# A change to a kernel

A Trainium2 kernel in raw Bass. Each change is traced through the code before it is run; then its result is given, and at the end why.

## The inputs

From the reference program:

~~~python
kernel_name = 'mk_cond_seq_d1_seqx_r4_61c717'
~~~

The reference program's inputs, by name, type and shape:

~~~text
x: float32 [128, 64, 256]
cond_2048: float32 [128, 512]
mask_BxSx1_fk1: float32 [128, 64, 1]
L0_cond_ln_w: float32 [256]
L0_cond_ln_b: float32 [256]
L0_cond_Wq: float32 [256, 256]
L0_cond_bq: float32 [256]
L0_cond_Wk: float32 [256, 256]
L0_cond_bk: float32 [256]
L0_cond_Wv: float32 [256, 256]
L0_cond_bv: float32 [256]
L0_cond_W_emb: float32 [512, 512]
L0_cond_b_emb: float32 [512]
L0_cond_ln2_w: float32 [256]
L0_cond_ln2_b: float32 [256]
L0_cond_W_out: float32 [256, 256]
L0_cond_b_out: float32 [256]
~~~

## The kernel

This version passes the check below. Parts that the changes do not touch are left out, as marked.

~~~python
import numpy as np
import concourse.bass as bass
from concourse import mybir
from contextlib import ExitStack
def build_layer(nc, x, cond_t, columns_in, b_qvk, mask_rows, wq, wk, wv, w_emb, w_out, b_out, out):
    fp32 = mybir.dt.float32
    f32r = mybir.dt.float32r
    ALU = mybir.AluOpType
    ACT = mybir.ActivationFunctionType
    AX = mybir.AxisListType
    P = 128
    ROWS, D = x.shape
    BATCH, SEQ = mask_rows.shape
    HEADS = 8
    DH = D // HEADS
# ... lines 16 to 23 stand in the diff
    AW = DH + 1
    EPS = 1e-5
    ctx = ExitStack()
    with ctx:
        def sb(name, shape, dt=fp32):
# ... lines 29 to 35 stand in the diff
        w_k_lo = sb("w_k_lo", [P, C, D], f32r)
        w_o_hi = sb("w_o_hi", [P, C, D], f32r)
        w_o_lo = sb("w_o_lo", [P, C, D], f32r)
        bo_all = sb("bo_all", [P, D])
        ident = sb("ident", [P, P])
# ... lines 41 to 47 stand in the diff
        lnw, lnb, ln2w, ln2b = (small[:, n * C:n * C + C] for n in range(4))
        b_e = small[:, 4 * C:6 * C]
        mask_c = small[:, 6 * C:]
        emb = sb("emb", [P, 2 * C, BATCH])
        brow = sb("brow", [1, 3 * D])
# ... lines 53 to 60 stand in the diff
        xhat = sb("xhat", [P, 2, T, D])
        xt_hi = sb("xt_hi", [P, C, GT], f32r)
        xt_lo = sb("xt_lo", [P, C, GT], f32r)
        kmax = sb("kmax", [P, C, GB])
        k_t = sb("k_t", [P, 2, C, GT])
        qmax = sb("qmax", [P, T, HEADS])
        q_s = sb("q_s", [P, 2, T, D])
        v_s = sb("v_s", [P, 2, T, HEADS, AW])
        e_k = sb("e_k", [P, T, D])
        kv = sb("kv", [P, GB, C, AW])
        rk = sb("rk", [P, 2, GB // 2, C])
        q_t = sb("q_t", [P, C, GT])
        rq = sb("rq", [P, T * C, HC])
        y_s = sb("y_s", [P, T, D])
        ystat = sb("ystat", [P, T, 6])
        ymv = sb("ymv", [P, T, 2])
        yr = sb("yr", [P, 4, T])
        z_s = sb("z_s", [P, C, GT])
        th = sb("th", [P, C, GT])
        h_s = sb("h_s", [P, C, GT])
        h_hi = sb("h_hi", [P, C, GT], f32r)
        h_lo = sb("h_lo", [P, C, GT], f32r)
        w_qv = q_t
        w_o = y_s[:, 0:C, :]
        w_k = y_s[:, C:2 * C, :]
        w_e = [z_s, h_s]
        cond = th[:, 0, :].rearrange("p (c b) -> p c b", c=EC)
        tanh_c = th[:, 1, :].rearrange("p (c b) -> p c b", c=EC)
        def bank(name):
            return ctx.enter_context(nc.psum_tensor(name, [P, 512], fp32))
        by = ctx.enter_context(nc.psum_tensor("by", [P, HC, 512], fp32))
        be = [by[:, 0, :], by[:, 1, :]]
        bt = [by[:, 2, :], by[:, 3, :]]
        bk_ = [bank("bk0"), bank("bk1")]
# ... lines 95 to 98 left out
        mask_in = sem("mask_in")
# ... lines 100 to 106 left out
        pick_d = sem("pick_d")
        sel_d = sem("sel_d")
        x_in = [sem("x_in0"), sem("x_in1")]
        stored = sem("stored")
# ... lines 111 to 118 left out
        n_ready = sem("n_ready")
# ... lines 120 to 122 left out
        xstat_d = sem("xstat_d")
        xmv_d = sem("xmv_d")
        xr_d = sem("xr_d")
        xhat_d = sem("xhat_d")
        xt_d = sem("xt_d")
        hi_d = sem("hi_d")
        lo_d = sem("lo_d")
        k_d = sem("k_d")
        kmax_d = sem("kmax_d")
        ksub_d = sem("ksub_d")
        kexp_d = sem("kexp_d")
        qv_d = sem("qv_d")
        v_d = sem("v_d")
        qmax_d = sem("qmax_d")
        qsub_d = sem("qsub_d")
        qexp_d = sem("qexp_d")
        ekt_d = sem("ekt_d")
        ek_d = sem("ek_d")
        att_d = sem("att_d")
        rk_d = sem("rk_d")
        kv_d = sem("kv_d")
        eqt_d = sem("eqt_d")
        qt_d = sem("qt_d")
        y_d = sem("y_d")
        rq_d = sem("rq_d")
        ys_d = sem("ys_d")
        ystat_d = sem("ystat_d")
        ymv_d = sem("ymv_d")
        yve_d = sem("yve_d")
        yr_d = sem("yr_d")
        yhat_d = sem("yhat_d")
# ... lines 154 to 156 left out
        th_d = sem("th_d")
        h_d = sem("h_d")
        hhi_d = sem("hhi_d")
        hlo_d = sem("hlo_d")
        xb_d = sem("xb_d")
        o_d = sem("o_d")
        res_d = sem("res_d")
        block = ctx.enter_context(nc.Block())
        def wait(eng, s, n):
            if isinstance(n, int) and n <= 0:
                return
            eng.wait_ge(s, n)
        def wait_apart(eng, s, n):
            wait(eng, s, n)
            if not isinstance(n, int):
                eng.nop(nofuse=True)
        def steps(eng, body, after_first=None):
            def at(i):
                body(i, i % 2, i + 1 < G, 0 <= i < G, 0 <= i - 1 < G, 0 <= i - 2 < G)
            at(-1)
            if after_first:
# ... lines 178 to 209 stand in the diff
            sp.dma_start(w_qv[:, :, D:2 * D], wv.rearrange("(c p) n -> p c n", p=P)).then_inc(wqv_in, 16)
            sp.dma_start(w_o, w_out.rearrange("(c p) n -> p c n", p=P)).then_inc(wo_in, 16)
# ... lines 212 to 233 stand in the diff
            pool.memset(neg_half[:, :], -0.5).then_inc(pool_init, 1)
            pool.wait_ge(id_zero, 1)
            pool.affine_select(out=ident[:, :], in_=ident[:, :], compare_op=ALU.not_equal, fill=1.0, base=0,
                               pattern=[[-1, P]], channel_multiplier=1).then_inc(pool_init, 1)
# ... lines 238 to 250 stand in the diff
                    if isinstance(g, int) and g == 0:
                        pool.wait_ge(mod_ready, C)
                    for c in range(C):
                        wait(pool, zs_d, 2 * g + c + 1)
                        shift(nc.gpsimd, g, c).then_inc(z_d, 1)
                if N:
# ... lines 257 to 303 stand in the diff
                              .rearrange("(c p) n -> p c n", p=P)).then_inc(we_in, 16)
# ... lines 305 to 352 stand in the diff
                        for j in range(2 * C):
                            nc.scalar.activation(emb[:, j, :], be[1][:, j * BATCH:(j + 1) * BATCH], ACT.Identity,
                                                 scale=0.5, bias=b_e[:, j:j + 1]).then_inc(emb_out, 1)
                    v_tile(i, par, 0)
                    v_tile(i, par, 1)
                if O:
# ... lines 359 to 382 stand in the diff
            steps(act, body)
        @block.vector
        def _(dve):
            done = [0]
            def link(ins):
                done[0] += 1
                ins.then_inc(setup_v, 1)
                dve.wait_ge(setup_v, done[0])
            def x_stats(g, parity):
# ... lines 392 to 402 stand in the diff
                link(nc.vector.tensor_tensor(lnb, lnb, lnw, ALU.subtract))
                link(nc.vector.memset(fold[:, :, :], 1.0))
                for c in range(C):
# ... lines 406 to 417 stand in the diff
                nc.vector.tensor_tensor(lo[:, :, :], w, hi[:, :, :].bitcast(fp32),
                                        ALU.subtract).then_inc(weights_ready, 1)
            def weights_k():
                dve.wait_ge(wk_in, 16)
                dve.wait_ge(beta_done, 1)
                for c in range(C):
                    last = nc.vector.scalar_tensor_tensor(w_k[:, c, :], w_k[:, c, :], lnw[:, c:c + 1],
                                                          bk_[0][:, 0:D], ALU.mult, ALU.add)
                link(last)
                split(w_k, w_k_hi, w_k_lo)
                dve.wait_ge(tanh_c_ready, 1)
                nc.vector.scalar_tensor_tensor(tanh_c[:, :, :], tanh_c[:, :, :], 1.0, cond[:, :, :],
                                               ALU.add, ALU.mult).then_inc(silu_c_ready, 1)
            def weights_qv():
                dve.wait_ge(wqv_in, 32)
                dve.wait_ge(beta_done, 2)
                for c in range(C):
                    last = nc.vector.scalar_tensor_tensor(w_qv[:, c, :], w_qv[:, c, :], lnw[:, c:c + 1],
                                                          bv_[0][:, :], ALU.mult, ALU.add)
                link(last)
                split(w_qv[:, :, :], w_qv_hi, w_qv_lo)
            def weights_o():
                dve.wait_ge(wo_in, 16)
                link(nc.vector.tensor_scalar(w_o, w_o, 0.5, None, ALU.mult))
                split(w_o, w_o_hi, w_o_lo)
            def modulation():
                dve.wait_ge(emb_out, 2 * C)
                link(nc.vector.tensor_scalar(emb[:, 0:C, :], emb[:, 0:C, :], 1.0, None, ALU.add))
                for c in range(C):
                    nc.vector.tensor_scalar(mod_scale[:, c, :], emb[:, c, :], ln2w[:, c:c + 1], None,
                                            ALU.mult)
                    nc.vector.scalar_tensor_tensor(mod_shift[:, c, :], emb[:, c, :], ln2b[:, c:c + 1],
                                                   emb[:, C + c, :], ALU.mult, ALU.add).then_inc(mod_ready, 1)
            def weights_k_o():
                weights_k()
                weights_o()
# ... lines 454 to 486 stand in the diff
                for c in range(C):
# ... lines 488 to 500 stand in the diff
                if N:
                    x_stats(i + 1, 1 - par)
                if B:
# ... lines 504 to 571 stand in the diff
        @block.tensor
        def _(pe):
            def mm(dst, lhsT, rhs, start, stop):
                return nc.tensor.matmul(dst, lhsT, rhs, start=start, stop=stop)
            def beta(dst, w, b0, n):
                for c in range(C):
                    mm(dst[:, 0:n], fold[:, c, :], w[:, c, :], c == 0, False)
                mm(dst[:, 0:n], inv_row[:, :], brow[:, b0:b0 + n], False, True).then_inc(beta_done, 1)
# ... lines 580 to 583 left out
            beta(bk_[0], w_k, 2 * D, D)
            pe.wait_ge(wqv_in, 32)
            beta(bv_[0], w_qv, 0, 2 * D)
            def emb_products():
                pe.wait_ge(silu_c_ready, 1)
                pe.wait_ge(we_in, 32)
                for j in range(2 * C):
                    for c in range(EC):
                        last = mm(be[1][:, j * BATCH:(j + 1) * BATCH], w_e[c // 2][:, c % 2, j * P:(j + 1) * P],
                                  tanh_c[:, c, :], c == 0, c == EC - 1)
# ... lines 594 to 601 stand in the diff
                parts = [(xt_hi, w_qv_hi), (xt_hi, w_qv_lo), (xt_lo, w_qv_hi)]
                for n, (a, w) in enumerate(parts):
                    for c in range(C):
                        last = mm(bqv[t][:, :], a[:, c, tok], w[:, c, :], n + c == 0,
                                  n == len(parts) - 1 and c == C - 1)
                last.then_inc(qv_d, 1)
            def exp_k_transposed(g, par):
                if isinstance(g, int) and g == 0:
# ... lines 610 to 628 stand in the diff
            def body(i, par, N, F, B, O):
# ... lines 630 to 638 stand in the diff
                if B:
                    exp_k_transposed(i - 1, par)
# ... lines 641 to 678 stand in the diff
                            col = (t * C + c) * AW
                            for h in range(HC):
                                ch = c * P + h * DH
                                last = mm(be[e][h * DH:h * DH + DH, col:col + AW], e_k[rows, t, ch:ch + DH],
                                          v_s[rows, 1 - par, t, c * HC + h, :], True, True)
                    last.then_inc(att_d, 1)
                if F:
                    if isinstance(i, int) and i == 0:
                        emb_products()
                        pe.wait_ge(weights_ready, 3)
                    qv_tile(i, 0)
                    qv_tile(i, 1)
                if B:
# ... lines 692 to 698 stand in the diff
                            for h in range(HC):
                                rows = slice(h * DH, h * DH + DH)
                                last = mm(by[e * SEQ:e * SEQ + SEQ, h, col:col + AW],
# ... lines 702 to 716 stand in the diff
                            for c in range(C):
                                mm(dst, h_hi[:, c, tok], w_o_hi[:, c, :], c == 0, False)
                                mm(dst, h_hi[:, c, tok], w_o_lo[:, c, :], False, False)
                            if t == 0:
                                wait(pe, hlo_d, 2 * g + 2)
                            for c in range(C):
                                last = mm(dst, h_lo[:, c, tok], w_o_hi[:, c, :], False, c == C - 1)
                        last.then_inc(o_d, 1)
            steps(pe, body)
_ARGS = ["x", "cond_t", "columns_in", "b_qvk", "mask_rows", "wq", "wk", "wv", "w_emb", "w_out", "b_out"]
def kernel(x, cond_2048, mask_BxSx1_fk1, L0_cond_ln_w, L0_cond_ln_b, L0_cond_Wq, L0_cond_bq, L0_cond_Wk, L0_cond_bk,
# ... lines 728 to 732 left out
    P = 128
    def columns(v):
        return np.ascontiguousarray(np.asarray(v).reshape(-1, P).T)
    mask = np.asarray(mask_BxSx1_fk1)
    vectors = [L0_cond_ln_w, L0_cond_ln_b, L0_cond_ln2_w, L0_cond_ln2_b, L0_cond_b_emb, mask.reshape(-1)]
    arrays = [np.asarray(x).reshape(b * s, d), np.ascontiguousarray(np.asarray(cond_2048).T),
              np.concatenate([columns(v) for v in vectors], axis=1),
# ... lines 740 to 751 left out
~~~

## The check

Each version is built for the chip and then run in the instruction-level simulator with its race detector on. The run must end, and the outputs must be finite and agree with the reference within bounds. A version can fail by a data race, a semaphore race, a deadlock, NaN or inf, wrong values, a read of memory that it has not written, or a refusal by the build. The simulator fills memory that was never written with NaN and refuses most reads of bytes that still belong to an earlier tile. The race detector takes semaphore waits and drains, with what follows from them, as order. Queue order serves between TensorE's matmuls and transposes, except in the row-tile case below; on another engine it does not order a compute instruction's write after an earlier compute instruction's read, whatever the distance. It also counts as data races, when nothing orders them, two engines on one PSUM bank and 32-partition quadrant, reads included; two matmuls from different row tiles of one tiling mode into one bank and quadrant; and two Pool instructions in which different Q7 cores both read or both write the same 16 partitions, the cores being counted from each operand's start partition. A wait on an engine's compute instruction covers its earlier compute instructions. Most reads of SBUF or PSUM bytes last written under another tensor's name are refused, padding included.

## Change 1, to the kernel above

~~~diff
--- before.py
+++ after.py
@@ -16,8 +16,11 @@
     C = D // P
     HC = HEADS // C
     GT = 512
-    G = ROWS // GT
     T = GT // P
+    TILES = [4] * 15 + [2, 2]
+    G = len(TILES)
+    R = ROWS // GT
+    LOOP = 5
     GB = GT // SEQ
     E = cond_t.shape[0]
     EC = E // P
@@ -29,7 +32,7 @@
             return ctx.enter_context(nc.sbuf_tensor(name, shape, dt))
         def sem(name):
             return ctx.enter_context(nc.semaphore(name))
-        x_all = sb("x_all", [P, G, T * D])
+        x_all = sb("x_all", [P, ROWS // P, D])
         w_qv_hi = sb("w_qv_hi", [P, C, 2 * D], f32r)
         w_qv_lo = sb("w_qv_lo", [P, C, 2 * D], f32r)
         w_k_hi = sb("w_k_hi", [P, C, D], f32r)
@@ -41,7 +44,7 @@
         mod_scale = sb("mod_scale", [P, C, BATCH])
         mod_shift = sb("mod_shift", [P, C, BATCH])
         n_all = sb("n_all", [P, GT], f32r)
-        pick = sb("pick", [P, G])
+        pick = sb("pick", [P, R])
         sel = sb("sel", [P, 2, P], f32r)
         neg_half = sb("neg_half", [P, T])
         small = sb("small", [P, 6 * C + ROWS // P])
@@ -53,8 +56,8 @@
         fold = sb("fold", [P, C, P])
         inv_row = sb("inv_row", [1, P])
         mask_r = sb("mask_r", [P, GT])
-        n_hi = n_all[0:G, :]
-        n_lo = n_all[32:32 + G, :]
+        n_hi = n_all[0:R, :]
+        n_lo = n_all[32:32 + R, :]
         xstat = sb("xstat", [P, T, 6])
         xmv = sb("xmv", [P, T, 2])
         xr = sb("xr", [P, 4, T])
@@ -178,32 +181,45 @@
                 after_first()
             for i in (0, 1, 2):
                 at(i)
-            with eng.Fori(1, G // 2 - 1) as turn:
+            with eng.Fori(1, LOOP + 1) as turn:
                 body(2 * turn + 1, 1, True, True, True, True)
                 body(2 * turn + 2, 0, True, True, True, True)
-            for i in range(G - 1, G + 2):
+            for i in range(2 * LOOP + 3, G + 2):
                 at(i)
         def last_step(i):
             return isinstance(i, int) and i == G + 1
         def last_y(i):
             return isinstance(i, int) and i == G
         def shift(eng, g, c):
-            z = z_s[:, c, :].rearrange("p (b s) -> p b s", s=SEQ)
-            return eng.tensor_tensor(z, z, mod_shift[:, c, span(g, GB)].unsqueeze(2).broadcast_to([P, GB, SEQ]),
+            n = size(g) * P
+            z = z_s[:, c, 0:n].rearrange("p (b s) -> p b s", s=SEQ)
+            return eng.tensor_tensor(z, z, mod_shift[:, c, batches(g)].unsqueeze(2).broadcast_to([P, n // SEQ, SEQ]),
                                      ALU.add)
-        def h_low(eng, c):
-            return eng.tensor_tensor(h_lo[:, c, :], h_s[:, c, :], h_hi[:, c, :].bitcast(fp32), ALU.subtract)
-        x_h = x.rearrange("(g t p) d -> g p t d", t=T, p=P)
-        o_h = out.rearrange("(g t p) d -> g p t d", t=T, p=P)
-        def group_of(tensor, g):
-            return tensor[:, g:g + 1, :] if isinstance(g, int) else tensor[:, bass.ds(g, 1), :]
-        def span(g, n):
-            return slice(g * n, g * n + n) if isinstance(g, int) else bass.ds(g * n, n)
+        def h_low(eng, g, c):
+            n = size(g) * P
+            return eng.tensor_tensor(h_lo[:, c, 0:n], h_s[:, c, 0:n], h_hi[:, c, 0:n].bitcast(fp32), ALU.subtract)
+        x_h = x.rearrange("(n p) d -> p n d", p=P)
+        o_h = out.rearrange("(n p) d -> p n d", p=P)
+        def tile0(g):
+            return sum(TILES[0:max(g, 0)]) if isinstance(g, int) else g * T
+        def pairs(g):
+            return tile0(g) // 2 if isinstance(g, int) else g * 2
+        def size(g):
+            return TILES[g] if isinstance(g, int) else T
+        def cut(first, n):
+            return slice(first, first + n) if isinstance(first, int) else bass.ds(first, n)
+        def x_of(g):
+            return x_all[:, cut(tile0(g), size(g)), :]
+        def x_tile(g, t):
+            return x_all[:, cut(tile0(g) + t, 1), :].rearrange("p n d -> p (n d)")
+        def batches(g):
+            return cut(tile0(g) * 2, size(g) * 2)
+        def last_pair(g, e):
+            return pairs(g) + (min(e, size(g) // 2 - 1) if isinstance(g, int) else e) + 1
         @block.sync
         def _(sp):
             def load_x(g, parity):
-                sp.dma_start(group_of(x_all, g).rearrange("p g (t d) -> p (g t) d", t=T),
-                             x_h[span(g, 1)].rearrange("g p t d -> p (g t) d")).then_inc(x_in[parity], 16)
+                sp.dma_start(x_of(g), x_h[:, cut(tile0(g), size(g)), :]).then_inc(x_in[parity], 16)
             sp.dma_start(w_k, wk.rearrange("(c p) n -> p c n", p=P)).then_inc(wk_in, 16)
             load_x(0, 0)
             sp.dma_start(w_qv[:, :, 0:D], wq.rearrange("(c p) n -> p c n", p=P)).then_inc(wqv_in, 16)
@@ -212,22 +228,21 @@
             load_x(1, 1)
             sp.dma_start(bo_all[:, :], b_out[None, :].broadcast_to([P, D])).then_inc(bo_in, 16)
             def store(g):
-                wait(sp, res_d, 2 * g + 2)
-                sp.dma_start(o_h[span(g, 1)].rearrange("g p t d -> p (g t) d"),
-                             group_of(x_all, g).rearrange("p g (t d) -> p (g t) d", t=T)).then_inc(stored, 16)
+                wait(sp, res_d, pairs(g + 1))
+                sp.dma_start(o_h[:, cut(tile0(g), size(g)), :], x_of(g)).then_inc(stored, 16)
             def body(i, par, N, F, B, O):
                 if N and not (isinstance(i, int) and i < 1):
-                    wait(sp, xstat_d, 4 * i)
+                    wait(sp, xstat_d, tile0(i))
                     load_x(i + 1, 1 - par)
                 if O and not (isinstance(i, int) and i < 3):
                     store(i - 3)
             steps(sp, body)
-            for e in range(2):
-                sp.wait_ge(res_d, 2 * (G - 1) + e + 1)
-                sp.dma_start(o_h[G - 1][:, 2 * e:2 * e + 2, :],
-                             x_all[:, G - 1, 2 * e * D:(2 * e + 2) * D].rearrange("p (t d) -> p t d", d=D)
-                             ).then_inc(stored, 16)
-            sp.wait_ge(stored, 16 * (G + 1))
+            last = tile0(G - 1)
+            for e in range(size(G - 1) // 2):
+                sp.wait_ge(res_d, pairs(G - 1) + e + 1)
+                sp.dma_start(o_h[:, last + 2 * e:last + 2 * e + 2, :],
+                             x_all[:, last + 2 * e:last + 2 * e + 2, :]).then_inc(stored, 16)
+            sp.wait_ge(stored, 16 * (G - 1 + size(G - 1) // 2))
         @block.gpsimd
         def _(pool):
             pool.memset(ident[:, :], 0.0).then_inc(id_zero, 1)
@@ -238,13 +253,13 @@
             pool.memset(inv_row[:, :], 1.0 / D).then_inc(pool_init, 1)
             pool.memset(n_all[:, :].bitcast(fp32), 0.0).then_inc(n_zero, 1)
             pool.wait_ge(pool_init, 2)
-            nc.gpsimd.tensor_tensor(pick[:, :], ident[:, 0:G], ident[:, 32:32 + G], ALU.add).then_inc(pick_d, 1)
+            nc.gpsimd.tensor_tensor(pick[:, :], ident[:, 0:R], ident[:, 32:32 + R], ALU.add).then_inc(pick_d, 1)
             pool.wait_ge(pick_d, 1)
             pool.memset(v_s[:, :, :, :, DH:AW], 1.0).then_inc(pool_init, 1)
             def select(g, parity):
                 wait(pool, k_d, 2 * g - 2)
                 nc.gpsimd.tensor_copy(sel[:, parity, :],
-                                      pick[:, span(g, 1)].broadcast_to([P, P])).then_inc(sel_d, 1)
+                                      pick[:, cut(tile0(g) // T if isinstance(g, int) else g, 1)].broadcast_to([P, P])).then_inc(sel_d, 1)
             def body(i, par, N, F, B, O):
                 if O and not last_step(i):
                     g = i - 2
@@ -257,47 +272,49 @@
                     g = i + 1
                     if isinstance(g, int) and g == 0:
                         pool.wait_ge(pool_init, 1)
-                    wait(pool, xhat_d, 4 * g)
-                    wait_apart(pool, xmv_d, 4 * g + 4)
-                    nc.gpsimd.tensor_scalar(xr[:, 0, :], xmv[:, :, 1], 1.0, EPS, ALU.mult, ALU.add).then_inc(xr_d, 1)
+                    wait(pool, xhat_d, tile0(g))
+                    wait_apart(pool, xmv_d, tile0(g + 1))
+                    n = size(g)
+                    nc.gpsimd.tensor_scalar(xr[:, 0, 0:n], xmv[:, 0:n, 1], 1.0, EPS, ALU.mult, ALU.add).then_inc(xr_d, 1)
                     wait(pool, xr_d, 4 * g + 1)
-                    nc.gpsimd.tensor_tensor(xr[:, 1, :], xr[:, 0, :], neg_half[:, :], ALU.pow).then_inc(xr_d, 1)
+                    nc.gpsimd.tensor_tensor(xr[:, 1, 0:n], xr[:, 0, 0:n], neg_half[:, 0:n], ALU.pow).then_inc(xr_d, 1)
                     wait(pool, xr_d, 4 * g + 2)
-                    nc.gpsimd.tensor_tensor(xr[:, 2, :], xmv[:, :, 0], xr[:, 1, :], ALU.mult).then_inc(xr_d, 1)
+                    nc.gpsimd.tensor_tensor(xr[:, 2, 0:n], xmv[:, 0:n, 0], xr[:, 1, 0:n], ALU.mult).then_inc(xr_d, 1)
                     wait_apart(pool, xr_d, 4 * g + 3)
-                    nc.gpsimd.tensor_scalar(xr[:, 3, :], xr[:, 2, :], -1.0, 1.0, ALU.mult, ALU.add).then_inc(xr_d, 1)
+                    nc.gpsimd.tensor_scalar(xr[:, 3, 0:n], xr[:, 2, 0:n], -1.0, 1.0, ALU.mult, ALU.add).then_inc(xr_d, 1)
                     select(g, 1 - par)
                 if O and not last_step(i):
                     g = i - 2
                     for c in range(C):
                         wait(pool, hhi_d, 2 * g + c + 1)
-                        wait(pool, o_d, 2 * g)
-                        h_low(nc.gpsimd, c).then_inc(hlo_d, 1)
-                if B:
-                    g = i - 1
-                    wait(pool, yhat_d, 4 * g)
+                        wait(pool, o_d, pairs(g))
+                        h_low(nc.gpsimd, g, c).then_inc(hlo_d, 1)
+                if B:
+                    g = i - 1
+                    n = size(g)
+                    wait(pool, yhat_d, tile0(g))
                     wait(pool, yve_d, 2 * g + 2)
-                    nc.gpsimd.tensor_tensor(yr[:, 1, :], yr[:, 0, :], neg_half[:, :], ALU.pow).then_inc(yr_d, 1)
+                    nc.gpsimd.tensor_tensor(yr[:, 1, 0:n], yr[:, 0, 0:n], neg_half[:, 0:n], ALU.pow).then_inc(yr_d, 1)
                     wait(pool, yr_d, 2 * g + 1)
-                    nc.gpsimd.tensor_tensor(yr[:, 3, :], yr[:, 2, :], yr[:, 1, :], ALU.mult).then_inc(yr_d, 1)
+                    nc.gpsimd.tensor_tensor(yr[:, 3, 0:n], yr[:, 2, 0:n], yr[:, 1, 0:n], ALU.mult).then_inc(yr_d, 1)
                     wait_apart(pool, yr_d, 2 * g + 2)
-                    for t in range(T) if not last_y(i) else (0, 1):
+                    for t in range(n // 2 if last_y(i) else n):
                         nc.gpsimd.tensor_scalar(y_s[:, t, :], y_s[:, t, :], yr[:, 1, t:t + 1], yr[:, 3, t:t + 1],
                                                 ALU.mult, ALU.add).then_inc(yhat_d, 1)
                 if F:
                     g = i
                     if isinstance(g, int) and g == 0:
                         pool.wait_ge(bo_in, 16)
-                    wait(pool, xhat_d, 4 * g + 4)
-                    xg = group_of(x_all, g).rearrange("p g (t d) -> p (g t) d", t=T)
-                    nc.gpsimd.tensor_tensor(xg, xg, bo_all[:, :].unsqueeze(1).broadcast_to([P, T, D]),
+                    wait(pool, xhat_d, tile0(g + 1))
+                    nc.gpsimd.tensor_tensor(x_of(g), x_of(g),
+                                            bo_all[:, :].unsqueeze(1).broadcast_to([P, size(g), D]),
                                             ALU.add).then_inc(xb_d, 1)
             steps(pool, body)
         @block.scalar
         def _(act):
             act.dma_start(small[:, :], columns_in).then_inc(small_in, 16)
             act.dma_start(brow[:, :], b_qvk[None, :]).then_inc(brow_in, 16)
-            act.dma_start(mask_r[0:G, :], mask_rows.rearrange("(g b) s -> g (b s)", b=GB)).then_inc(mask_in, 16)
+            act.dma_start(mask_r[0:R, :], mask_rows.rearrange("(g b) s -> g (b s)", b=GB)).then_inc(mask_in, 16)
             act.dma_start(cond[:, :, :], cond_t.rearrange("(c p) b -> p c b", p=P)).then_inc(cond_in, 16)
             for n in range(2):
                 act.dma_start(w_e[n][:, :, :], w_emb[n * 2 * P:(n + 1) * 2 * P, :]
@@ -305,48 +322,48 @@
             act.wait_ge(cond_in, 16)
             nc.scalar.activation(tanh_c[:, :, :], cond[:, :, :], ACT.Tanh, scale=0.5).then_inc(tanh_c_ready, 1)
             def v_tile(i, par, t):
-                wait(act, qv_d, 4 * i + t + 1)
+                wait(act, qv_d, tile0(i) + t + 1)
                 if t == 0:
                     wait(act, att_d, i - 1)
                 nc.scalar.activation(v_s[:, par, t, :, 0:DH],
                                      bqv[t][:, D:2 * D].rearrange("p (h d) -> p h d", d=DH), ACT.Copy,
-                                     scale=mask_c[:, i * T + t:i * T + t + 1] if isinstance(i, int)
-                                     else mask_c[:, bass.ds(i * T + t, 1)]).then_inc(v_d, 1)
+                                     scale=mask_c[:, cut(tile0(i) + t, 1)]).then_inc(v_d, 1)
             def body(i, par, N, F, B, O):
                 if F:
                     for c in range(C):
                         wait(act, xt_d, 2 * i + c + 1)
-                        wait(act, qv_d, 4 * i)
-                        nc.scalar.activation(xt_hi[:, c, :], bt[c][:, :], ACT.Copy).then_inc(hi_d, 1)
-                if B:
-                    g = i - 1
-                    for e in range(2):
-                        wait(act, ekt_d, 2 * g + e + 1)
+                        wait(act, qv_d, tile0(i))
+                        nc.scalar.activation(xt_hi[:, c, 0:size(i) * P], bt[c][:, 0:size(i) * P], ACT.Copy).then_inc(hi_d, 1)
+                if B:
+                    g = i - 1
+                    for e in range(size(g) // 2):
+                        wait(act, ekt_d, pairs(g) + e + 1)
                         wait(act, att_d, g)
                         nc.scalar.activation(e_k[:, 2 * e:2 * e + 2, :].rearrange("p t d -> p (t d)"), be[e][:, :],
                                              ACT.Copy).then_inc(ek_d, 1)
                 if B:
                     g = i - 1
-                    for e in range(2):
-                        wait(act, qsub_d, 4 * g + 2 * e + 2)
+                    for e in range(size(g) // 2):
+                        wait(act, qsub_d, tile0(g) + 2 * e + 2)
                         q2 = q_s[:, 1 - par, 2 * e:2 * e + 2, :].rearrange("p t d -> p (t d)")
                         nc.scalar.activation(q2, q2, ACT.Exp).then_inc(qexp_d, 1)
                 if F:
                     for c in range(C):
                         wait(act, ksub_d, 2 * i + c + 1)
-                        nc.scalar.activation(k_t[:, par, c, :], k_t[:, par, c, :], ACT.Exp).then_inc(kexp_d, 1)
+                        kk = k_t[:, par, c, 0:size(i) * P]
+                        nc.scalar.activation(kk, kk, ACT.Exp).then_inc(kexp_d, 1)
                 if B:
                     g = i - 1
                     wait(act, y_d, g)
                     for c in range(C):
                         wait(act, eqt_d, 2 * g + c + 1)
-                        nc.scalar.activation(q_t[:, c, :], bt[c][:, :], ACT.Copy).then_inc(qt_d, 1)
+                        nc.scalar.activation(q_t[:, c, 0:size(g) * P], bt[c][:, 0:size(g) * P], ACT.Copy).then_inc(qt_d, 1)
                 if O:
                     g = i - 2
                     for c in range(C):
                         wait(act, z_d, 2 * g + c + 1)
                         wait(act, h_d, 2 * g)
-                        nc.scalar.activation(th[:, c, :], z_s[:, c, :], ACT.Tanh, scale=0.5).then_inc(th_d, 1)
+                        nc.scalar.activation(th[:, c, 0:size(g) * P], z_s[:, c, 0:size(g) * P], ACT.Tanh, scale=0.5).then_inc(th_d, 1)
                 if F:
                     if isinstance(i, int) and i == 0:
                         act.wait_ge(emb_done, 1)
@@ -359,24 +376,23 @@
                     g = i - 2
                     for c in range(C):
                         wait(act, h_d, 2 * g + c + 1)
-                        wait(act, o_d, 2 * g)
-                        nc.scalar.activation(h_hi[:, c, :], h_s[:, c, :], ACT.Copy).then_inc(hhi_d, 1)
+                        wait(act, o_d, pairs(g))
+                        nc.scalar.activation(h_hi[:, c, 0:size(g) * P], h_s[:, c, 0:size(g) * P], ACT.Copy).then_inc(hhi_d, 1)
                 if N:
                     g = i + 1
                     wait(act, xr_d, 4 * g + 4)
                     wait(act, xt_d, 2 * g - 2)
-                    for t in range(T):
+                    for t in range(size(g)):
                         nc.scalar.activation(xhat[:, 1 - par, t, :],
-                                             group_of(x_all, g)[:, :, t * D:t * D + D].rearrange("p g n -> p (g n)"),
-                                             ACT.Identity, scale=xr[:, 1, t:t + 1],
+                                             x_tile(g, t), ACT.Identity, scale=xr[:, 1, t:t + 1],
                                              bias=xr[:, 3, t:t + 1]).then_inc(xhat_d, 1)
                 if F:
-                    v_tile(i, par, 2)
-                    v_tile(i, par, 3)
+                    for t in range(2, size(i)):
+                        v_tile(i, par, t)
                 if B and last_y(i):
                     g = i - 1
                     wait(act, yr_d, 2 * g + 2)
-                    for t in (2, 3):
+                    for t in range(size(g) // 2, size(g)):
                         nc.scalar.activation(y_s[:, t, :], y_s[:, t, :], ACT.Identity, scale=yr[:, 1, t:t + 1],
                                              bias=yr[:, 3, t:t + 1]).then_inc(yhat_d, 1)
             act.wait_ge(small_in, 16)
@@ -392,11 +408,10 @@
                 first = isinstance(g, int)
                 wait(dve, x_in[parity], 16 * (g // 2 + 1) if first else 8 * (g - parity) + 16)
                 wait(dve, xr_d, 4 * g)
-                for t in range(T):
-                    nc.vector.bn_stats(xstat[:, t, :], group_of(x_all, g)[:, :, t * D:t * D + D]
-                                       .rearrange("p g n -> p (g n)")).then_inc(xstat_d, 1)
-                for t in range(T):
-                    wait_apart(dve, xstat_d, 4 * g + t + 1)
+                for t in range(size(g)):
+                    nc.vector.bn_stats(xstat[:, t, :], x_tile(g, t)).then_inc(xstat_d, 1)
+                for t in range(size(g)):
+                    wait_apart(dve, xstat_d, tile0(g) + t + 1)
                     nc.vector.bn_aggr(xmv[:, t, :], xstat[:, t, :]).then_inc(xmv_d, 1)
             def fold_and_mask():
                 dve.wait_ge(small_in, 16)
@@ -406,12 +421,12 @@
                     nc.vector.tensor_scalar(fold[:, c, :], fold[:, c, :], lnb[:, c:c + 1], 1.0 / D,
                                             ALU.mult, ALU.mult).then_inc(fold_ready, 1)
                 dve.wait_ge(mask_in, 16)
-                link(nc.vector.tensor_scalar(mask_r[0:G, :], mask_r[0:G, :], -1.0, 1.0, ALU.mult, ALU.add))
-                link(nc.vector.tensor_scalar(mask_r[0:G, :], mask_r[0:G, :], -1000000.0, None, ALU.mult))
+                link(nc.vector.tensor_scalar(mask_r[0:R, :], mask_r[0:R, :], -1.0, 1.0, ALU.mult, ALU.add))
+                link(nc.vector.tensor_scalar(mask_r[0:R, :], mask_r[0:R, :], -1000000.0, None, ALU.mult))
                 dve.wait_ge(n_zero, 1)
-                nc.vector.tensor_copy(n_hi, mask_r[0:G, :]).then_inc(n_ready, 1)
+                nc.vector.tensor_copy(n_hi, mask_r[0:R, :]).then_inc(n_ready, 1)
                 dve.wait_ge(n_ready, 1)
-                nc.vector.tensor_tensor(n_lo, mask_r[0:G, :], n_hi.bitcast(fp32),
+                nc.vector.tensor_tensor(n_lo, mask_r[0:R, :], n_hi.bitcast(fp32),
                                         ALU.subtract).then_inc(n_ready, 1)
             def split(w, hi, lo):
                 link(nc.vector.tensor_copy(hi[:, :, :], w))
@@ -454,33 +469,35 @@
             def q_tiles(i, par, tiles):
                 q = [b[:, 0:D].rearrange("p (h d) -> p h d", d=DH) for b in bqv]
                 for t in tiles:
-                    wait(dve, v_d, 4 * i + t + 1)
-                    wait(dve, qsub_d, 4 * i + t - 3)
+                    wait(dve, v_d, tile0(i) + t + 1)
+                    wait(dve, qsub_d, tile0(i) + t - 3)
                     nc.vector.tensor_reduce(out=qmax[:, t, :], in_=q[t], axis=AX.X, op=ALU.max).then_inc(qmax_d, 1)
                 for t in tiles:
                     if t == 0:
                         wait(dve, eqt_d, 2 * i - 2)
-                    wait(dve, qmax_d, 4 * i + t + 1)
+                    wait(dve, qmax_d, tile0(i) + t + 1)
                     nc.vector.tensor_tensor(q_s[:, par, t, :].rearrange("p (h d) -> p h d", d=DH), q[t],
                                             qmax[:, t, :].unsqueeze(2).broadcast_to([P, HEADS, DH]),
                                             ALU.subtract).then_inc(qsub_d, 1)
             def z_scaled(g):
+                n = size(g) * P
                 for c in range(C):
                     wait(dve, yt_d, 2 * g + c + 1)
                     wait(dve, h_d, 2 * g)
                     nc.vector.tensor_tensor(
-                        z_s[:, c, :].rearrange("p (b s) -> p b s", s=SEQ),
-                        be[c][:, :].rearrange("p (b s) -> p b s", s=SEQ),
-                        mod_scale[:, c, span(g, GB)].unsqueeze(2).broadcast_to([P, GB, SEQ]),
+                        z_s[:, c, 0:n].rearrange("p (b s) -> p b s", s=SEQ),
+                        be[c][:, 0:n].rearrange("p (b s) -> p b s", s=SEQ),
+                        mod_scale[:, c, batches(g)].unsqueeze(2).broadcast_to([P, n // SEQ, SEQ]),
                         ALU.mult).then_inc(zs_d, 1)
                     if isinstance(g, int) and last_step(g + 2):
                         wait(dve, zs_d, 2 * g + c + 1)
                         shift(nc.vector, g, c).then_inc(z_d, 1)
             def body(i, par, N, F, B, O):
                 if F:
+                    n = size(i) * P
                     for c in range(C):
                         wait(dve, hi_d, 2 * i + c + 1)
-                        nc.vector.tensor_tensor(xt_lo[:, c, :], bt[c][:, :], xt_hi[:, c, :].bitcast(fp32),
+                        nc.vector.tensor_tensor(xt_lo[:, c, 0:n], bt[c][:, 0:n], xt_hi[:, c, 0:n].bitcast(fp32),
                                                 ALU.subtract).then_inc(lo_d, 1)
                     if isinstance(i, int) and i == 0:
                         weights_qv()
@@ -488,13 +505,13 @@
                     if F:
                         wait(dve, k_d, 2 * i + c + 1)
                         wait(dve, ksub_d, 2 * i + c - 1)
-                        kk = bk_[c][:, :].rearrange("p (b s) -> p b s", s=SEQ)
-                        nc.vector.tensor_reduce(out=kmax[:, c, :], in_=kk, axis=AX.X, op=ALU.max).then_inc(kmax_d, 1)
+                        kk = bk_[c][:, 0:n].rearrange("p (b s) -> p b s", s=SEQ)
+                        nc.vector.tensor_reduce(out=kmax[:, c, 0:n // SEQ], in_=kk, axis=AX.X, op=ALU.max).then_inc(kmax_d, 1)
                         wait(dve, kmax_d, 2 * i + c + 1)
                         if c == 0:
-                            wait(dve, ekt_d, 2 * i - 2)
-                        nc.vector.tensor_tensor(k_t[:, par, c, :].rearrange("p (b s) -> p b s", s=SEQ), kk,
-                                                kmax[:, c, :].unsqueeze(2).broadcast_to([P, GB, SEQ]),
+                            wait(dve, ekt_d, pairs(i - 1))
+                        nc.vector.tensor_tensor(k_t[:, par, c, 0:n].rearrange("p (b s) -> p b s", s=SEQ), kk,
+                                                kmax[:, c, 0:n // SEQ].unsqueeze(2).broadcast_to([P, n // SEQ, SEQ]),
                                                 ALU.subtract).then_inc(ksub_d, 1)
                     if O and c == 0:
                         z_scaled(i - 2)
@@ -504,68 +521,71 @@
                     g = i - 1
                     wait(dve, att_d, g + 1)
                     wait(dve, kv_d, 2 * g)
-                    sums = [be[e][:, 0:GB // 2 * C * AW].rearrange("p (b c n) -> p b c n", c=C, n=AW)
+                    n = size(g)
+                    sums = [be[e][:, 0:n * C * AW].rearrange("p (b c n) -> p b c n", c=C, n=AW)
                             for e in range(2)]
                     for e in range(2):
-                        nc.vector.reciprocal(rk[:, e, :, :], sums[e][:, :, :, DH]).then_inc(rk_d, 1)
+                        nc.vector.reciprocal(rk[:, e, 0:n, :], sums[e][:, :, :, DH]).then_inc(rk_d, 1)
                     wait(dve, y_d, g)
                     for e in range(2):
                         wait(dve, rk_d, 2 * g + e + 1)
                         nc.vector.tensor_tensor(
-                            kv[:, e:GB:2, :, :], sums[e],
-                            rk[:, e, :, :].unsqueeze(3).broadcast_to([P, GB // 2, C, AW]),
+                            kv[:, e:2 * n:2, :, :], sums[e],
+                            rk[:, e, 0:n, :].unsqueeze(3).broadcast_to([P, n, C, AW]),
                             ALU.mult).then_inc(kv_d, 1)
                 if O:
                     g = i - 2
                     for c in range(C):
                         wait(dve, th_d, 2 * g + c + 1)
                         wait(dve, hlo_d, 2 * g)
-                        nc.vector.scalar_tensor_tensor(h_s[:, c, :], th[:, c, :], 1.0, z_s[:, c, :],
+                        n = size(g) * P
+                        nc.vector.scalar_tensor_tensor(h_s[:, c, 0:n], th[:, c, 0:n], 1.0, z_s[:, c, 0:n],
                                                        ALU.add, ALU.mult).then_inc(h_d, 1)
                     if last_step(i):
                         for c in range(C):
                             wait(dve, hhi_d, 2 * g + c + 1)
-                            wait(dve, o_d, 2 * g)
-                            h_low(nc.vector, c).then_inc(hlo_d, 1)
+                            wait(dve, o_d, pairs(g))
+                            h_low(nc.vector, g, c).then_inc(hlo_d, 1)
                 if F:
                     q_tiles(i, par, (0, 1))
                 if B:
                     g = i - 1
-                    y_of = by[:, :, 0:T * C * AW].rearrange("p h (j n) -> p j h n", n=AW)
-                    TC = T * C // 2
+                    n = size(g)
+                    y_of = by[:, :, 0:n * C * AW].rearrange("p h (j n) -> p j h n", n=AW)
+                    TC = 2 * C
                     wait(dve, yt_d, 2 * g)
-                    wait(dve, ys_d, 2 * g)
+                    wait(dve, ys_d, pairs(g))
                     wait(dve, yr_d, 2 * g)
                     wait(dve, y_d, g + 1)
-                    nc.vector.reciprocal(rq[:, :, :], y_of[:, :, :, DH]).then_inc(rq_d, 1)
+                    nc.vector.reciprocal(rq[:, 0:n * C, :], y_of[:, :, :, DH]).then_inc(rq_d, 1)
                     wait(dve, rq_d, g + 1)
-                    for n in range(2):
-                        half = slice(n * TC, n * TC + TC)
+                    for m in range(n // 2):
+                        half = slice(m * TC, m * TC + TC)
                         nc.vector.tensor_tensor(
-                            y_s[:, 2 * n:2 * n + 2, :].rearrange("p t (c h d) -> p (t c) h d", c=C, h=HC),
+                            y_s[:, 2 * m:2 * m + 2, :].rearrange("p t (c h d) -> p (t c) h d", c=C, h=HC),
                             y_of[:, half, :, 0:DH],
                             rq[:, half, :].unsqueeze(3).broadcast_to([P, TC, HC, DH]),
                             ALU.mult).then_inc(ys_d, 1)
-                    for t in range(T):
-                        wait(dve, ys_d, 2 * g + t // 2 + 1)
+                    for t in range(n):
+                        wait(dve, ys_d, pairs(g) + t // 2 + 1)
                         nc.vector.bn_stats(ystat[:, t, :], y_s[:, t, :]).then_inc(ystat_d, 1)
-                    for t in range(T):
-                        wait_apart(dve, ystat_d, 4 * g + t + 1)
+                    for t in range(n):
+                        wait_apart(dve, ystat_d, tile0(g) + t + 1)
                         nc.vector.bn_aggr(ymv[:, t, :], ystat[:, t, :]).then_inc(ymv_d, 1)
-                    wait(dve, yhat_d, 4 * g)
-                    wait_apart(dve, ymv_d, 4 * g + 4)
-                    nc.vector.tensor_scalar(yr[:, 0, :], ymv[:, :, 1], 1.0, EPS, ALU.mult, ALU.add).then_inc(yve_d, 1)
-                    nc.vector.tensor_scalar(yr[:, 2, :], ymv[:, :, 0], -1.0, None, ALU.mult).then_inc(yve_d, 1)
+                    wait(dve, yhat_d, tile0(g))
+                    wait_apart(dve, ymv_d, tile0(g + 1))
+                    nc.vector.tensor_scalar(yr[:, 0, 0:n], ymv[:, 0:n, 1], 1.0, EPS, ALU.mult, ALU.add).then_inc(yve_d, 1)
+                    nc.vector.tensor_scalar(yr[:, 2, 0:n], ymv[:, 0:n, 0], -1.0, None, ALU.mult).then_inc(yve_d, 1)
                 if isinstance(i, int) and i == 0:
                     modulation()
-                if F:
+                if F and size(i) > 2:
                     q_tiles(i, par, (2, 3))
                 if O:
                     g = i - 2
                     wait(dve, xb_d, g + 1)
-                    for e in range(2):
-                        wait(dve, o_d, 2 * g + e + 1)
-                        xg = group_of(x_all, g)[:, :, 2 * e * D:2 * e * D + 2 * D].rearrange("p g n -> p (g n)")
+                    for e in range(size(g) // 2):
+                        wait(dve, o_d, pairs(g) + e + 1)
+                        xg = x_all[:, cut(tile0(g) + 2 * e, 2), :].rearrange("p n d -> p (n d)")
                         nc.vector.tensor_tensor(xg, bv_[e][:, :], xg, ALU.add).then_inc(res_d, 1)
             fold_and_mask()
             steps(dve, body, weights_k_o)
@@ -594,8 +614,10 @@
                 last.then_inc(emb_done, 1)
             def qv_tile(i, t):
                 if t < 2:
-                    wait(pe, qsub_d, 4 * i + t - 3)
-                    wait(pe, res_d, 2 * (i - 3) + t + 1)
+                    if not (isinstance(i, int) and i < 1):
+                        wait(pe, qsub_d, tile0(i - 1) + t + 1)
+                    if not (isinstance(i, int) and i < 3):
+                        wait(pe, res_d, last_pair(i - 3, t))
                 else:
                     wait(pe, ksub_d, 2 * i + t - 1)
                 tok = slice(t * P, t * P + P)
@@ -610,19 +632,19 @@
                     pe.wait_ge(emb_out, 2 * C)
                     pe.wait_ge(pool_init, 4)
                 wait(pe, kexp_d, 2 * g + 2)
-                for e in range(2):
-                    wait(pe, ys_d, 2 * (g - 1) + 2)
+                for e in range(size(g) // 2):
+                    wait(pe, ys_d, pairs(g))
                     for t in (2 * e, 2 * e + 1):
                         for c in range(C):
                             last = nc.tensor.transpose(be[e][:, (t % 2) * D + c * P:(t % 2) * D + c * P + P],
                                                        k_t[:, 1 - par, c, t * P:t * P + P], ident[:, :])
                     last.then_inc(ekt_d, 1)
             def y_transposed(g, B):
-                wait(pe, yhat_d, 4 * g + 4)
+                wait(pe, yhat_d, tile0(g + 1))
                 for c in range(C):
                     if B:
-                        wait(pe, ek_d, 2 * g + c + 3)
-                    for t in range(T):
+                        wait(pe, ek_d, last_pair(g + 1, c))
+                    for t in range(size(g)):
                         last = nc.tensor.transpose(be[c][:, t * P:t * P + P], y_s[:, t, c * P:c * P + P],
                                                    ident[:, :])
                     last.then_inc(yt_d, 1)
@@ -630,9 +652,10 @@
                 if F:
                     for c in range(C):
                         if c == 0:
-                            wait(pe, xhat_d, 4 * i + 4)
-                        wait(pe, ys_d, 2 * (i - 2) + 2)
-                        for t in range(T):
+                            wait(pe, xhat_d, tile0(i + 1))
+                        if not (isinstance(i, int) and i < 2):
+                            wait(pe, ys_d, pairs(i - 1))
+                        for t in range(size(i)):
                             last = nc.tensor.transpose(bt[c][:, t * P:t * P + P], xhat[:, par, t, c * P:c * P + P],
                                                        ident[:, :])
                         last.then_inc(xt_d, 1)
@@ -641,38 +664,44 @@
                 for c in range(C):
                     if F:
                         out_c = slice(c * P, c * P + P)
-                        wait_apart(pe, qsub_d, 4 * i + c - 1)
+                        if not (isinstance(i, int) and i < 1):
+                            if size(i - 1) > 2:
+                                wait_apart(pe, qsub_d, tile0(i - 1) + c + 3)
+                            else:
+                                wait(pe, ksub_d, 2 * i + c - 1)
+                        n = size(i) * P
                         if isinstance(i, int) and i == 0 and c == 0:
                             pe.wait_ge(n_ready, 2)
                             pe.wait_ge(weights_ready, 1)
                         if c == 0:
                             wait(pe, sel_d, i + 1)
-                        mm(bk_[c][:, :], sel[:, par, :], n_all[:, :], True, False)
+                        first = tile0(i) % T * P if isinstance(i, int) else 0
+                        mm(bk_[c][:, 0:n], sel[:, par, :], n_all[:, first:first + n], True, False)
                         wait(pe, hi_d, 2 * i + 2)
                         for j in range(C):
-                            mm(bk_[c][:, :], w_k_hi[:, j, out_c], xt_hi[:, j, :], False, False)
-                            mm(bk_[c][:, :], w_k_lo[:, j, out_c], xt_hi[:, j, :], False, False)
+                            mm(bk_[c][:, 0:n], w_k_hi[:, j, out_c], xt_hi[:, j, 0:n], False, False)
+                            mm(bk_[c][:, 0:n], w_k_lo[:, j, out_c], xt_hi[:, j, 0:n], False, False)
                         wait(pe, lo_d, 2 * i + 2)
                         for j in range(C):
-                            last = mm(bk_[c][:, :], w_k_hi[:, j, out_c], xt_lo[:, j, :], False, j == C - 1)
+                            last = mm(bk_[c][:, 0:n], w_k_hi[:, j, out_c], xt_lo[:, j, 0:n], False, j == C - 1)
                         last.then_inc(k_d, 1)
                     if O and c == 0:
                         y_transposed(i - 2, B)
                 if B:
                     g = i - 1
-                    wait(pe, qexp_d, 2 * g + 2)
+                    wait(pe, qexp_d, pairs(g + 1))
                     for c in range(C):
                         wait(pe, lo_d, 2 * (g + 1) + c + 1 if F else 2 * G)
-                        for t in range(T):
+                        for t in range(size(g)):
                             last = nc.tensor.transpose(bt[c][:, t * P:t * P + P], q_s[:, 1 - par, t, c * P:c * P + P],
                                                        ident[:, :])
                         last.then_inc(eqt_d, 1)
                 if B:
                     g = i - 1
-                    wait(pe, ek_d, 2 * g + 2)
+                    wait(pe, ek_d, pairs(g + 1))
                     wait(pe, zs_d, 2 * g)
-                    wait_apart(pe, v_d, 4 * g + 4)
-                    for b in range(GB):
+                    wait_apart(pe, v_d, tile0(g + 1))
+                    for b in range(2 * size(g)):
                         t, e = b // 2, b % 2
                         rows = slice(e * SEQ, e * SEQ + SEQ)
                         for c in range(C):
@@ -692,7 +721,7 @@
                     g = i - 1
                     wait(pe, kv_d, 2 * g + 2)
                     wait(pe, qt_d, 2 * g + 2)
-                    for b in range(GB):
+                    for b in range(2 * size(g)):
                         t, e = b // 2, b % 2
                         for c in range(C):
                             col = (t * C + c) * AW
@@ -702,15 +731,15 @@
                                           q_t[rows, c, b * SEQ:b * SEQ + SEQ], kv[rows, b, c, :], True, True)
                     last.then_inc(y_d, 1)
                 if F:
-                    qv_tile(i, 2)
-                    qv_tile(i, 3)
+                    for t in range(2, size(i)):
+                        qv_tile(i, t)
                 if O:
                     g = i - 2
                     wait(pe, hhi_d, 2 * g + 2)
-                    for e in range(2):
-                        wait(pe, qsub_d, 4 * i + e + 1 if F else 4 * G)
+                    for e in range(size(g) // 2):
+                        wait(pe, qsub_d, tile0(i) + e + 1 if F else tile0(G))
                         if not F:
-                            wait(pe, res_d, 2 * g + e - 1)
+                            wait(pe, res_d, last_pair(g - 1, e))
                         for t in (2 * e, 2 * e + 1):
                             tok = slice(t * P, t * P + P)
                             dst = bv_[e][:, (t % 2) * D:(t % 2) * D + D]
~~~

### Trace

1. The diff, in order.
- Constants: `TILES` (15 fours, two twos), `G`, `R`, `LOOP`; `x_all`, `pick`, `n_hi` and `n_lo` reshaped.
- `steps`: loop bounds. New helpers `tile0`, `pairs`, `size`, `cut`, `x_of`, `x_tile`, `batches`, `last_pair`; `shift` and `h_low` sized.
- SP: loads, stores, waits on xstat_d and res_d, final count of stored.
- Pool: `sel`, `xr`, `yr`, `h_lo`, `y_s`, bias add.
- ACT: v, xt_hi, e_k, q, k, q_t, th, h_hi, xhat and last yhat by size.
- DVE: statistics, q tiles, z, k, kv, y, residual by size; q tiles 2 and 3 skipped for short groups.
- PE: transposes, k, qv, attention, y and output by size; bank waits rewritten for bk_, bv_, be, bt.

2. Geometry. `by` has HC=4 banks and be and bt each take two for C=2, so D=256, HEADS=8, DH=32, AW=33. The 128-row tile holds two batches (`tile0(g) * 2`), and `rows = slice(e * SEQ, ...)` with e up to 1 agrees with SEQ=64, GB=8. TILES sums to 64, so ROWS=8192 fits if R=16. The old loop ended at `G//2 - 1` with static steps to G+1, consistent with G=16. New G=17. tile0(15)=60, tile0(16)=62, tile0(17)=64; pairs are 30, 31, 32.

3. Trips. Static -1,0,1,2; turns 1..5 give i=3..12; static 13..18. No step is missed or repeated. The largest symbolic group is i+1=13, which is full, so `size` returning T is right. Is `size` ever called with -1, which would read TILES[-1]=2? N gives g≥0, B and O are gated, and `last_pair(i - 3, t)` and `size(i - 1)` sit behind `isinstance` guards. `pairs(-1)` is 0 by the max. Closed.

4. x storage. [P,64,256] fp32 is 64 KiB, as before; other tiles keep their sizes. Even groups 0..16 give nine loads and x_stats(16) waits 16*(8+1)=144. Load i+1 waits `tile0(i)`, the statistics of i-1, so one same-parity load is in flight at a time. Distinct x_all ranges never overlap. Stores: i=3..18 stores groups 0..15, sixteen increments; the tail adds one after res_d 32. The wait is 16*(16+1)=272, exactly the total.

5. Mask product. Group 15 picks row 60//4=15 and first=0; group 16 picks 62//4=15 and first=2*128=256. `n_all[:, 256:512]` is the other half. `sel` parity 0 for group 16 is rewritten after k_d 30, group 14's products. Closed.

6. bk_ reuse. Step 15 waits qsub_d 56+c+3=59+c, tiles 2 and 3 of group 14. Step 16 has size(15)=2, so it waits ksub_d 31+c; ksub of group 15 for c is number 2*15+c+1=31+c. Group 15 puts no qv tile in bk_, so that is the last reader. The ACT reads of group 14 tiles precede qsub through v_d. The alias list `bqv` is in left-out lines; the ksub wait in qv_tile for t≥2 fits bk_.

7. Does q_tiles(16) overwrite qmax too early? The wait is qsub_d 62+t-3=59+t, while group 15's read of qmax[:, t] is number 61+t. It is too low by two on its own, and DVE queue order gives nothing for write after read. Before it stands v_d 62+t+1: ACT's v_tile followed qv_d 63+t, whose matmul followed PE's wait `qsub_d, tile0(i - 1) + t + 1` = 61+t. The chain ends in the DVE wait, so group 15's read is complete. DVE's own kmax_d waits in step 16 also cover earlier instructions. Closed.

8. bv_ reuse. qv_tile(16,t) waits res_d 26+t+1, group 13. Output of 14 in step 16 waits qsub_d 63 and 64. Step 17, group 15, e=0: qsub_d 64 and res_d last_pair(14,0)=29, the read of bv_[0] by group 14. Step 18: last_pair(15,0)=30+0+1=31. Each names the preceding reader of bank 0; bank 1 is not written after group 14.

9. be and bt with a short group. Step 16: the e_k transposes for 15 touch only be[0] after ys_d 30. y_transposed(14) c=1 writes be[1], waiting ek_d last_pair(15,1)=31; the last readers of be[1] are group 14's ys products, counted by ys_d 30, already waited. ACT's `be[e][:, :]` reads 512 columns, filled by two tiles of 256. Attention of 15 waits ek_d 31 and zs_d 30. sums cover 2*2*33=132 columns, all written for b=0..3, t up to 1. Step 17: ys_d 31 before be and the q transposes in bt, plus lo_d 34=2*17. Step 18 y_transposed(16) waits yhat_d 64, which follows ys. Different row tiles still go to different banks (e for attention, h for y).

10. In step 9 the `sums` width was given as n*C*AW=2*2*33=132, matching col=(t*C+c)*33 up to 99+33. kv slice 0:4:2 and 1:4:2 has two entries, equal to rk[:, e, 0:2]. y_of is j=4; the single half 0:4 feeds y_s[:,0:2], and rq[:,0:4,:] is written. TC=2*C=4 equals the old T*C//2.

11. Is a tail ever read unwritten? xt_hi/lo, k_t, q_t, z_s, th, h_s, h_hi, h_lo are written and read on 0:256 in groups 15 and 16. The DVE local `n` is tokens inside F and is reset to tiles in B before use; z_scaled has its own. kk and kmax use 256//64=4 batches. `mod_scale[:, c, batches(16)]` is 124:128, four entries.

12. Counters. qsub_d, qmax_d, v_d, qv_d end at 64; qexp_d, ekt_d, ek_d, ys_d, o_d, res_d at 32; yhat_d at 64. Last y: Pool takes tile 0, ACT tile 1; PE waits 64, the full total. Waits for 62 are met by Pool alone, since ACT's increment follows yr_d 34 and Pool's yr 34 follows yve_d 34, issued after DVE's yhat wait. Pool's own wait precedes it too. No ambiguous increment.

13. Other reuse. k_t: pairs(i-1), the ekt of i-2. h_hi and h_lo: o_d pairs(g), through g-1. yr: yhat_d tile0(g). xr: xhat_d tile0(g). x_of bias add: xhat_d tile0(g+1), then xb_d before the residual. Operands stay legal: Pool touches SBUF only, outputs stay inside one bank, and the symbolic slices are `bass.ds` with constant lengths.

14. Weighing. The riskiest new access is the qmax rewrite in group 16, whose own wait is two short; it is closed by `wait(dve, v_d, tile0(i) + t + 1)` through PE's qsub wait. The next is bk_ at step 16, closed by ksub_d. No fault was met; the forecast is a pass, with remaining doubt on left-out alias lines and builder slicing.

Verdict before the run: it passes the check (chance of passing: 88 in 100).

### Result

The version passed the check. It also gave the right result on a Trainium2 chip.

## Why change 1 passed

A near version deadlocked:

~~~text
DeadlockException: Deadlock detected!
simulate(): machine quiescent with 60 timeline(s) still parked — deadlock:
  core 0 I-1266: parked on SemWait { wait: SyncWait { sync_type: semaphore, id: 143, ant_name: Some("ekt_d"), wait_mode: sem_ge_imm, wait_value: Some(31), wait_reg: None }, receive_overhead_ns: 7 }
  core 0 I-191: parked on SemWait { wait: SyncWait { sync_type: semaphore, id: 128, ant_name: Some("xmv_d"), wait_mode: sem_ge_imm, wait_value: Some(8), wait_reg: None }, receive_overhead_ns: 35 }
[cut]
~~~

From that version to this one:

~~~diff
--- before.py
+++ after.py
@@ -202,5 +202,5 @@
         o_h = out.rearrange("(n p) d -> p n d", p=P)
         def tile0(g):
-            return sum(TILES[0:g]) if isinstance(g, int) else g * T
+            return sum(TILES[0:max(g, 0)]) if isinstance(g, int) else g * T
         def pairs(g):
             return tile0(g) // 2 if isinstance(g, int) else g * 2
~~~

The easiest place to break was step 0, where a group index goes below zero. The old wait before the first write of `k_t`, `wait(dve, ekt_d, 2 * i - 2)`, came to -2 at i=0 and was skipped by `n <= 0`. The new one is `wait(dve, ekt_d, pairs(i - 1))`. With `max(g, 0)`, `pairs(-1)` is 0 and is skipped too.

In the near version `sum(TILES[0:-1])` is 62, so `pairs(-1)` is 31. That is the message's `ekt_d` with wait value 31. ACT also waits for 31, at g=15, but could not get there, so the parked wait is DVE's.

It can never be met. The first `ekt_d` increment needs `kexp_d` 2, which needs both `ksub_d` increments of group 0, and those stand behind this wait. DVE also never reaches `x_stats(1)`, so Pool parks on `xmv_d` 8, which is `tile0(2)`.

The rule comes from the code: a negative Python slice bound counts from the end, while `wait` skips only values of 0 or less. For the short groups, `last_pair`, the `size(i - 1) > 2` branch with `ksub_d`, and the chain through `v_d` keep the buffers ordered.

The trace in hindsight. The forecast was right. Step 3 decided it: `pairs(-1)` "is 0 by the max", the very point where the near version breaks, though the trace did not name there the `ekt_d` wait that uses it; step 13 did, for later groups. Step 6 rested partly on left-out lines for the aliases in `bqv`. The pass settles, for the simulator, the doubts about those aliases and about builder slicing that step 14 left open.

To carry over. When wait counts given by a formula are replaced by prefix sums over a Python list, evaluate each at the first steps: a negative index that once gave a skipped wait can slice from the end and ask for a count never reached.
